# A change to a kernel

A Trainium2 kernel in raw Bass. Each change is traced through the code before it is run; then its result is given, and at the end why.

## The kernel

This version passes the check below. Parts that the changes do not touch are left out, as marked.

~~~python
from contextlib import ExitStack
import concourse.bass as bass
from concourse import mybir
P = 128
ALU = mybir.AluOpType
ACT = mybir.ActivationFunctionType
F32 = mybir.dt.float32
BF16 = mybir.dt.bfloat16
I32 = mybir.dt.int32
U32 = mybir.dt.uint32
AX_X = mybir.AxisListType.X
LOW = -1.0e30
LN_EPS = 1e-5
DEN_EPS = 1e-16
def ge(engine, sem, count):
    if isinstance(count, int) and count <= 0:
        return
    engine.wait_ge(sem, count)
def wait_turn(engine, turn, sems, others=(), steps=1):
    count = engine.snap(turn)
    for sem in sems:
        engine.wait_ge(sem, count + (steps - 1) if steps > 1 else count)
    for sem, other in others:
        ge(engine, sem, other)
    engine.reg_add(turn, turn, steps)
def gnn_ffn(nc, x, src, dst, edge_attr, Wqkv, bqkv, Wk_rpe, bk_rpe, Wq_rpe, bq_rpe,
            gamma, beta, Wr, br, W1, b1, W2, b2, out):
    N, DIM = x.shape
    E, NA = edge_attr.shape
    DH = Wk_rpe.shape[1]
    D = 8
    H = DH // D
    DV = DIM // H
    SCALE = float(D) ** -0.5
    PARTS = 3
    KW = PARTS * DH // 2
    KV = KW + DIM
    KD = DIM // P
    NX, _, HID = W1.shape
    MH = HID // P
    NB = -(-N // P)
    TAIL = N - (NB - 1) * P
    SHIFT = 7
    EP = 125
# ... lines 45 to 51 stand in the diff
    NG = (E + NB * (GS - 1)) // GS
    RING = 4
    NG = -(-NG // RING) * RING
    NSLOT = NG * GS
    F_T, F_S, F_B, F_EA = 0, 1, 2, 3
    AUG = NA + 1
    STK = 6 * AUG
    RW = F_EA + STK // 2
    LEAD = G
    DVA = DV + 1
    AW = H * DVA
# ... lines 63 to 65 left out
    CB = 5
    NCH = NB // CB
    NC = NB * TOP
    NT = (NC * P + NX * (P - 1)) // P
# ... lines 70 to 73 left out
    kv_dram = nc.dram_tensor("kv_table", (N, KV), F32, kind="Internal").ap()
    rec_dram = nc.dram_tensor("sorted_edges", (NSLOT + LEAD, RW), F32, kind="Internal").ap()
    routed_dram = nc.dram_tensor("routed_rows", (NT * P, DIM), F32, kind="Internal").ap()
# ... lines 77 to 81 left out
    with ExitStack() as ctx:
        where = [ctx]
        def sb(name, shape, dt=F32):
            return where[0].enter_context(nc.sbuf_tensor(name, shape, dt))
        def sem(name):
            return ctx.enter_context(nc.semaphore(name))
        bank = [ctx.enter_context(nc.psum_tensor(f"bank{n}", [P, 512], F32)) for n in range(8)]
        ident = sb("ident", [P, P])
        identb = sb("identb", [P, P], BF16)
# ... lines 91 to 93 left out
        zrows = sb("zrows", [P, DIM])
        iotab = sb("iotab", [P, P], BF16)
        blk_i = sb("blk_i", [1, NG], I32)
        xs = sb("xs", [P, NB, DIM])
        q_tab = sb("q_tab", [P, NB, PARTS, DH], BF16)
        acc = sb("acc", [P, NB * AW])
        Wrpe = sb("Wrpe", [STK, 2 * DH], BF16)
        stats = sb("stats", [P, 8])
        mv = sb("mv", [P, NB, 2])
        rstd = sb("rstd", [P, NB])
        std = sb("std", [P, NB])
# ... lines 105 to 109 left out
        s_f = sb("s_f", [EP, EC])
# ... lines 111 to 113 left out
        loB = [sb(f"loB{n}", [EP, TB, P], BF16) for n in range(2)]
        loBT = [sb(f"loBT{n}", [P, TB, P]) for n in range(2)]
# ... lines 116 to 119 left out
        prior = sb("prior", [EP, TB])
        pos = [sb(f"pos{n}", [EP, TB], I32) for n in range(2)]
        recb = [sb(f"recb{n}", [EP, TB, RW]) for n in range(2)]
# ... lines 123 to 133 left out
        Wqkv_s = sb("Wqkv_s", [P, KD, 2 * DH + DIM])
        bias = sb("bias", [P, 2 * DH + DIM])
        wraw = sb("wraw", [STK, 2 * DH])
        wpart = [sb(f"wpart{n}", [STK, 2 * DH], BF16) for n in range(PARTS)]
        wres = sb("wres", [STK, 2 * DH])
        wmask = sb("wmask", [STK, 4])
        wsum = [sb(f"wsum{n}", [STK, 2 * DH]) for n in range(2)]
# ... lines 141 to 150 stand in the diff
        attn = ExitStack()
        where[0] = attn
        rec = [sb(f"rec{n}", [P, G, RW]) for n in range(RING)]
        before = [sb(f"before{n}", [P, 1]) for n in range(RING)]
        kv = [sb(f"kv{n}", [P, G, KV]) for n in range(RING)]
        oh = [sb(f"oh{n}", [P, G, P], BF16) for n in range(2)]
        oh32 = [sb(f"ohw{n}", [P, G, P]) for n in range(RING)]
# ... lines 158 to 160 left out
        eaT = [sb(f"eaT{n}", [STK, GS], BF16) for n in range(2)]
# ... lines 162 to 221 left out
        tle = sb("tle", [BR, NT, NX])
        texp = sb("texp", [BR, NT])
        routing.close()
        where[0] = ffn
        xt = [sb(f"xt{n}", [P, DIM]) for n in range(TR)]
        xtT = [sb(f"xtT{n}", [P, KD, P]) for n in range(TR)]
        hid = [sb(f"hid{n}", [P, HID]) for n in range(TR)]
        hidT = [sb(f"hidT{n}", [P, HID]) for n in range(TR)]
        yt = [sb(f"yt{n}", [P, DIM]) for n in range(TR)]
# ... lines 231 to 237 stand in the diff
            wstk recb_const e1_ready e2_ready eres_ready e3_ready lead_done qk_chain qkp1 qkp2 qkp3 qtab_ready
            qk_done ke_ready prod_done c_ready ct_done fw_ready sm_ready dlt_ready dbuf_ready smt_done diff_ready dT_ready
            f_done fac_ready w_exp w_ready seg_done acc_scaled acc_done init_ready
            ex_w ex_small hb_raw rowc hb_chain hbst_ready prep prep_act norm_ready hnT_done xnT_ready logit_done router router_ready
            route route_pe route_act slot_ready filled zrows_ready sent0 xt_ready0 xt_ready1 xt_ready2 tx_done xt_copied sel_ready
            h_done gelu_done th_done hT_copied y_done y_copied stored0 stored1 stored2
            yg_ready0 yg_ready1 yg_ready2 yg_ready3 yg_ready4 combined out_done""".split()
        S = {}
# ... lines 246 to 251 left out
        def batches(engine, body):
            body(0, 0)
            body(1, 1)
            with engine.Fori(2, NBATCH - 2, 2) as i:
                body(i, 0)
                body(i + 1, 1)
            body(NBATCH - 2, 0)
            body(NBATCH - 1, 1)
        def groups(engine, body):
# ... lines 261 to 265 left out
            for k in range(RING):
                body(NG - RING + k, k, NG // RING - 1)
        def tiles(engine, body):
            for k in range(TR):
                body(k, k, 0)
            with engine.Fori(1, NT // TR - 1) as i:
                for k in range(TR):
                    body(TR * i + k, k, i)
            for k in range(TR):
                body(NT - TR + k, k, NT // TR - 1)
# ... lines 276 to 284 stand in the diff
            sp.dma_start(s_i[:, :], src.rearrange("(p c) -> p c", c=EC)).then_inc(S["in_src"], 16)
            sp.dma_start(t_i[:, :], dst.rearrange("(p c) -> p c", c=EC)).then_inc(S["in_ea"], 16)
            sp.dma_start(xs[:, 0:NB - 1, :], x[0:(NB - 1) * P, :].rearrange("(b p) d -> p b d", p=P)).then_inc(S["in_x"], 16)
            sp.wait_ge(S["init_ready"], 2)
            sp.dma_start(xs[0:TAIL, NB - 1, :], x[(NB - 1) * P:N, :]).then_inc(S["in_x"], 16)
            sp.dma_start(Wqkv_s[:, :, :], Wqkv.rearrange("(k p) n -> p k n", p=P)).then_inc(S["in_w"], 16)
            sp.dma_start(bias[:, :], bqkv.partition_broadcast(P)).then_inc(S["in_w"], 16)
            sp.dma_start(ea_raw[:, :], edge_attr.rearrange("(p c) a -> p (c a)", c=EC)).then_inc(S["in_ea"], 16)
            for n in range(STK // AUG):
                r = n * AUG
                sp.dma_start(wraw[r:r + NA, 0:DH], Wq_rpe).then_inc(S["in_small"], 16)
                sp.dma_start(wraw[r:r + NA, DH:2 * DH], Wk_rpe).then_inc(S["in_small"], 16)
                sp.dma_start(wraw[r + NA:r + AUG, 0:DH], bq_rpe.rearrange("(a n) -> a n", a=1)).then_inc(S["in_small"], 16)
                sp.dma_start(wraw[r + NA:r + AUG, DH:2 * DH], bk_rpe.rearrange("(a n) -> a n", a=1)).then_inc(S["in_small"], 16)
            sp.wait_ge(S["pad_ready"], 4)
# ... lines 300 to 321 stand in the diff
                ge(sp, S["tr_ea"], g - RING + 1)
                ge(sp, S[f"kv_ready{k}"], i * 16 * G)
                for tile, source, a, b in ((rec[k][:, :, :].rearrange("p j r -> p (j r)"), rec_groups, 0, G * RW),
# ... lines 325 to 330 stand in the diff
                sp.dma_start(hb[n * NX:(n + 1) * NX, 0:HID], b1).then_inc(S["hb_raw"], 16)
                sp.dma_start(hb[n * NX:(n + 1) * NX, HID:HB], b2).then_inc(S["hb_raw"], 16)
            sp.dma_start(gamT[:, :], gamma.rearrange("(k p) -> p k", p=P), allow_slow_non_contiguous=True).then_inc(S["ex_small"], 16)
            sp.dma_start(betT[:, :], beta.rearrange("(k p) -> p k", p=P), allow_slow_non_contiguous=True).then_inc(S["ex_small"], 16)
            sp.dma_start(Wr_s[:, :, :], Wr.rearrange("(k p) e -> p k e", p=P)).then_inc(S["ex_small"], 16)
            sp.dma_start(br_s[:, :], br.partition_broadcast(P)).then_inc(S["ex_small"], 16)
            for m in range(MH):
                sp.dma_start(W2s[:, m, :].rearrange("p (e d) -> p e d", d=DIM),
                             W2[:, m * P:(m + 1) * P, :].rearrange("e p d -> p e d")).then_inc(S["ex_w"], 16)
            sp.wait_ge(S["sent0"], 16 * NC)
            sp.wait_ge(S["route"], ROUTE)
            def load_tile(t, k, i):
                ge(sp, S["tx_done"], t - TR + 1)
                sp.dma_start(xt[k][:, :], routed_dram[bass.ds(t * P, P), :]).then_inc(S[f"xt_ready{k}"], 16)
            def store_tile(t, k):
                sp.wait_ge(S["y_copied"], t + 1)
                sp.dma_start(results_dram[bass.ds(t * P, P), :], yt[k][:, :]).then_inc(S[f"stored{k}"], 16)
# ... lines 348 to 448 left out
        def _(dve):
# ... lines 450 to 457 left out
            V.tensor_copy(s_f[:, :], s_i[:, :]).then_inc(S["chain"], 1)
            V.tensor_scalar(pos[0][:, :], s_i[:, 0:TB], 0, None, ALU.logical_shift_right).then_inc(S["chain"], 1)
# ... lines 460 to 465 left out
            V.tensor_copy(b_f[:, :].rearrange("p (a b) -> p a b", a=4), loBT[0][0:EP, 0:4, 0:100].bitcast(I32)).then_inc(S["chain"], 1)
# ... lines 467 to 470 left out
            V.tensor_copy(a_cols, loBT[1][0:EP, 0:4, 0:100].bitcast(I32)).then_inc(S["chain"], 1)
# ... lines 472 to 485 left out
            dve.wait_ge(S["hist"], NBATCH)
            V.tensor_copy(tot[:, :], bank[7][:, 0:NB]).then_inc(S["tot_sb"], 1)
            dve.wait_ge(S["base_mm"], 1)
            V.tensor_scalar(bsum[:, :], bank[7][:, 64:64 + NB], float(GS - 1), None, ALU.add).then_inc(S["chain"], 1)
            dve.wait_ge(S["chain"], 7)
            V.tensor_copy(ngrp_i[:, :], bsum[:, :]).then_inc(S["chain"], 1)
            dve.wait_ge(S["chain"], 8)
            V.tensor_scalar(ngrp_i[:, :], ngrp_i[:, :], GSHIFT, None, ALU.logical_shift_right).then_inc(S["chain"], 1)
            dve.wait_ge(S["chain"], 9)
            V.tensor_copy(ngrp[:, :], ngrp_i[:, :]).then_inc(S["chain"], 1)
            dve.wait_ge(S["chain"], 10)
            V.tensor_tensor_scan(incl[:, :], ngrp[:, :], zrow[:, :], 0.0, ALU.add, ALU.add).then_inc(S["chain"], 1)
            dve.wait_ge(S["chain"], 11)
            V.tensor_tensor(excl[:, :], incl[:, :], ngrp[:, :], ALU.subtract).then_inc(S["chain"], 1)
            dve.wait_ge(S["chain"], 12)
            V.scalar_tensor_tensor(tot[:, :], excl[:, :], float(GS), bank[7][:, 128:128 + NB], ALU.mult, ALU.add)\
                .then_inc(S["base_ready"], 1)
            dve.wait_ge(S["base_ready"], 1)
            V.tensor_scalar(cnt[0][:, 0, :], tot[:, :], float(LEAD), None, ALU.add).then_inc(S["base_ready"], 1)
            V.tensor_tensor(gle[:, :, :], incl[0:1, None, :].to_broadcast([1, NG, NB]), gid[:, :, None].to_broadcast([1, NG, NB]), ALU.is_le).then_inc(S["chain"], 1)
            dve.wait_ge(S["chain"], 13)
# ... lines 507 to 568 stand in the diff
            def counts(i, k):
                dve.wait_ge(S["loB_used"], i + 1)
                ge(dve, S["lk_done"], i)
                for j in range(TB):
                    nxt = cnt[k][:, j + 1, :] if j + 1 < TB else cnt[1 - k][:, 0, :]
                    V.tensor_tensor(nxt, cnt[k][:, j, :], bank[k][:, j * NB:(j + 1) * NB], ALU.add).then_inc(S["cnt_ready"], 1)
                    dve.wait_ge(S["cnt_ready"], i * TB + (j + 1))
            def after_first_part(i, k):
                raw = ea_raw[:, bass.ds(i * (TB * NA), TB * NA)].rearrange("p (j a) -> p j a", a=NA)
                parts = recb[k][:, :, F_EA:RW].bitcast(BF16).rearrange("p j (b a) -> p j b a", a=AUG)
                dve.wait_ge(S["e1_ready"], i + 1)
                V.tensor_tensor(eres[k][:, :, :], raw, parts[:, :, 0, 0:NA], ALU.subtract).then_inc(S["eres_ready"], 1)
            def third_part(i, k):
                parts = recb[k][:, :, F_EA:RW].bitcast(BF16).rearrange("p j (b a) -> p j b a", a=AUG)
                dve.wait_ge(S["e2_ready"], i + 1)
                V.tensor_tensor(parts[:, :, 2, 0:NA], eres[k][:, :, :], parts[:, :, 1, 0:NA], ALU.subtract)\
                    .then_inc(S["e3_ready"], 1)
            def slots(i, k):
                dve.wait_ge(S["sbc_done"], i + 1)
                for j in range(TB):
                    col = s_f[:, i * TB + j:i * TB + j + 1] if isinstance(i, int) else s_f[:, bass.ds(i * TB + j, 1)]
                    V.scalar_tensor_tensor(same[:, j, :], bank[4 + j // 4][0:EP, (j % 4) * P:(j % 4) * P + EP], col,
                                           lower[0:EP, 0:EP], ALU.is_equal, ALU.mult,
                                           accum_out=within[:, j:j + 1]).then_inc(S["within_ready"], 1)
                dve.wait_ge(S["lk_done"], i + 1)
                V.tensor_tensor(picked[:, :, :], bank[6][0:EP, 0:TB * NB].rearrange("p (j a) -> p j a", a=NB),
                                hiA[:, bass.ds(i * TB, TB), :], ALU.mult).then_inc(S["pos_chain"], 1)
                dve.wait_ge(S["pos_chain"], 2 * i + 1)
                V.tensor_reduce(prior[:, :], picked[:, :, :], AX_X, ALU.add).then_inc(S["pos_chain"], 1)
                dve.wait_ge(S["pos_chain"], 2 * i + 2)
# ... lines 599 to 635 stand in the diff
            V.memset(dbuf[:, :], 0.0).then_inc(S["init_ready"], 1)
            dve.wait_ge(S["init_ready"], 4)
            def onehots(g, k, i):
                dve.wait_ge(S[f"rec_ready{k}"], 32 * i + 32)
                ge(dve, S["tr_oh"], g - 1)
# ... lines 641 to 644 left out
                V.tensor_tensor(new[k % 2][:, 1:G], rec[k][:, 1:G, F_S], rec[k][:, 0:G - 1, F_S], ALU.not_equal)
                V.tensor_tensor(new[k % 2][:, 0:1], rec[k][:, 0, F_S:F_S + 1], before[k][:, :], ALU.not_equal).then_inc(S["new_ready"], 1)
# ... lines 647 to 650 left out
            def scores(g, k):
                dve.wait_ge(S["ke_ready"], g + 1)
                for a in range(2):
                    V.tensor_tensor(prod[:, 2 * a:2 * a + 2, :],
                                    bank[3 + a][:, :].rearrange("p (j c) -> p j c", c=2 * DH)[:, :, 0:DH],
                                    ke[:, 2 * a:2 * a + 2, :], ALU.mult).then_inc(S["prod_done"], 1)
                dve.wait_ge(S["prod_done"], 2 * g + 2)
                V.tensor_reduce(cc[k % 2][:, :, :].rearrange("p j h -> p (j h)"),
                                prod[:, :, :].rearrange("p j (h d) -> p (j h) d", d=D), AX_X, ALU.add).then_inc(S["c_ready"], 1)
# ... lines 660 to 726 left out
            def norms(c):
# ... lines 728 to 732 left out
                def moments(table):
# ... lines 734 to 824 left out
            left = hb
            for n in range(PARTS):
                route(V.tensor_copy(hbpart[n][:, :], left[:, :]))
                if n + 1 < PARTS:
                    route(V.tensor_tensor(hbres[n][:, :], left[:, :], hbpart[n][:, :], ALU.subtract))
                    left = hbres[n]
# ... lines 831 to 840 left out
            def choose(t, k):
                ge(dve, S["y_done"], t - TR + 1)
                V.tensor_copy(selw[k][:, :], sel[:, bass.ds(t, 1)].to_broadcast([BR, P])).then_inc(S["sel_ready"], 1)
# ... lines 844 to 847 left out
            def copy_results(t, k, i):
                dve.wait_ge(S["y_done"], t + 1)
                ge(dve, S[f"stored{k}"], 16 * i)
                V.tensor_copy(yt[k][:, :], bank[5 + k][:, 0:DIM]).then_inc(S["y_copied"], 1)
# ... lines 852 to 858 left out
            with dve.Fori(0, NCH) as c:
                for k in range(CB):
                    b = c * CB + k
                    xb = xs[:, bass.ds(b, 1), :].rearrange("p a d -> p (a d)")
                    dve.wait_ge(S[f"yg_ready{k}"], 16 * TOP * (c + 1))
                    V.scalar_tensor_tensor(xb, yg[k][:, 0, :], w0[:, bass.ds(b, 1)], xb, ALU.mult, ALU.add).then_inc(S["combined"], 1)
                    dve.wait_ge(S["combined"], TOP * b + 1)
                    V.scalar_tensor_tensor(xb, yg[k][:, 1, :], w1[:, bass.ds(b, 1)], xb, ALU.mult, ALU.add).then_inc(S["combined"], 1)
# ... lines 867 to 902 stand in the diff
                raw = ea_raw[:, bass.ds(i * (TB * NA), TB * NA)].rearrange("p (j a) -> p j a", a=NA)
                parts = recb[k][:, :, F_EA:RW].bitcast(BF16).rearrange("p j (b a) -> p j b a", a=AUG)
                for b in (0, 3, 5):
                    ins = A.activation(parts[:, :, b, 0:NA], raw, ACT.Copy)
                ins.then_inc(S["e1_ready"], 1)
# ... lines 908 to 918 stand in the diff
                A.activation(ohT[k % 2][:, :], bank[0][:, :].bitcast(BF16)[:, 0:GS], ACT.Copy).then_inc(S["oht_copied"], 1)
                act.wait_ge(S["tr_ea"], g + 1)
                A.activation(eaT[k % 2][:, :], bank[1][0:STK, :].bitcast(BF16)[:, 0:GS], ACT.Copy).then_inc(S["eat_copied"], 1)
                act.wait_ge(S["tr_s"], g + 1)
                ge(act, S["sm_ready"], g - RING + 1)
                A.activation(pen[k][:, 0:GS], bank[2][0:H, :], ACT.Copy).then_inc(S["pen_ready"], 1)
                ge(act, S["seg_done"], g - RING + 1)
                A.activation(oh32[k][:, :, :], oh[k % 2][:, :, :], ACT.Copy).then_inc(S["oh32_ready"], 1)
# ... lines 927 to 933 left out
            def exps(g, k):
                act.wait_ge(S["diff_ready"], g + 1)
                ge(act, S["seg_done"], g - 1)
                A.activation(wv[k % 2][:, :, :, DV], diff[k][:, :, :], ACT.Exp).then_inc(S["w_exp"], 1)
            def factor(g, k):
                act.wait_ge(S["f_done"], g + 1)
                A.activation(fac[k][:, :], bank[6][:, 0:H], ACT.Exp).then_inc(S["fac_ready"], 1)
# ... lines 941 to 960 left out
            def normed_turned(c):
                act.wait_ge(S["hnT_done"], c + 1)
                ge(act, S["logit_done"], c)
                for k in range(KD):
                    A.activation(xnT[:, k, 0:4 * P], bank[k][:, :], ACT.Identity, scale=gamT[:, k:k + 1], bias=betT[:, k:k + 1])
                    ins = A.activation(xnT[:, k, 4 * P:CB * P], bank[2][:, k * P:(k + 1) * P], ACT.Identity,
                                       scale=gamT[:, k:k + 1], bias=betT[:, k:k + 1])
# ... lines 968 to 975 left out
            def copy_tile(t, k):
                act.wait_ge(S["tx_done"], t + 1)
                ge(act, S["h_done"], t - TR + 1)
                for a in range(KD):
                    ins = A.activation(xtT[k][:, a, :], bank[0][:, a * P:(a + 1) * P], ACT.Identity,
                                       scale=gamT[:, a:a + 1], bias=betT[:, a:a + 1])
                ins.then_inc(S["xt_copied"], 1)
            def gelu(t, k):
                act.wait_ge(S["h_done"], t + 1)
                ge(act, S["th_done"], t - TR + 1)
                A.activation(hid[k][:, :], bank[1 + k][:, :], ACT.Gelu).then_inc(S["gelu_done"], 1)
# ... lines 987 to 997 left out
        def _(pe):
            T = nc.tensor
# ... lines 1000 to 1002 left out
            def histogram(i, k):
                pe.wait_ge(S["onehot"], i + 1)
                for j in range(TB):
                    mm = T.matmul(bank[7][:, 0:NB], loB[k][:, j, :],
                                  hiA[:, bass.ds(i * TB + j, 1), :].rearrange("p a n -> p (a n)"),
                                  start=(isinstance(i, int) and i == 0 and j == 0),
                                  stop=(isinstance(i, int) and i == NBATCH - 1 and j == TB - 1), skip_group_check=True)
                mm.then_inc(S["hist"], 1)
            batches(pe, histogram)
            pe.wait_ge(S["consts"], 9)
            pe.wait_ge(S["tot_sb"], 1)
            T.matmul(bank[7][:, 64:64 + NB], ones[:, :], tot[:, :], start=True, stop=True, skip_group_check=True)
# ... lines 1015 to 1064 stand in the diff
                pe.wait_ge(S["loBT_ready"], i + 1)
                pe.wait_ge(S["cnt_ready"], (i + 1) * TB)
                ge(pe, S["pos_chain"], 2 * i)
                for j in range(TB):
# ... lines 1069 to 1093 stand in the diff
            pe.wait_ge(S["qtab_ready"], NB)
            def turn_edges(g, k, i):
                pe.wait_ge(S["oh_ready"], g + 1)
                ge(pe, S["oht_copied"], g)
                for j in range(G):
                    mm = T.transpose(bank[0][:, :].bitcast(BF16)[:, j * P:(j + 1) * P], oh[k % 2][:, j, :], identb[:, :])
                mm.then_inc(S["tr_oh"], 1)
                pe.wait_ge(S[f"rec_ready{k}"], 32 * i + 32)
                ge(pe, S["eat_copied"], g)
                for j in range(G):
                    mm = T.transpose(bank[1][0:STK, :].bitcast(BF16)[:, j * P:(j + 1) * P], rec[k][:, j, F_EA:RW].bitcast(BF16),
                                     identb[:, :])
                mm.then_inc(S["tr_ea"], 1)
                pe.wait_ge(S["newr_ready"], g + 1)
                ge(pe, S["pen_ready"], g)
                for j in range(G):
                    mm = T.transpose(bank[2][0:H, j::G], newr[k % 2][:, j, :], ident[:, :])
                mm.then_inc(S["tr_s"], 1)
            def queries_keys(g, k, i):
# ... lines 1113 to 1117 left out
                for j in range(G):
# ... lines 1119 to 1124 left out
                    for a in range(PARTS):
                        mm = T.matmul(o[:, DH:2 * DH], identb[:, :], kv[k][:, j, 0:KW].bitcast(BF16)[:, a * DH:(a + 1) * DH],
                                      start=False, stop=(a == PARTS - 1), skip_group_check=True)
                mm.then_inc(S["qk_done"], 1)
            def turn_scores(g, k):
                pe.wait_ge(S["c_ready"], g + 1)
                ge(pe, S["fw_ready"], g)
                for j in range(G):
                    mm = T.transpose(bank[5][0:H, j::G], cc[k % 2][:, j, :], ident[:, :])
# ... lines 1134 to 1149 left out
            def segment_sums(g, k):
                pe.wait_ge(S["w_ready"], g + 1)
                ge(pe, S["acc_done"], g)
                for j in range(G):
                    mm = T.matmul(bank[7][:, 0:AW], oh32[k][:, j, :], wv[k % 2][:, j, :, :].rearrange("p h d -> p (h d)"),
# ... lines 1155 to 1178 left out
            def turn_normed(c):
                pe.wait_ge(S["norm_ready"], c + 1)
                ge(pe, S["xnT_ready"], c)
                for k in range(KD):
                    for q in range(CB):
                        o = bank[k][:, q * P:(q + 1) * P] if q < 4 else bank[2][:, k * P:(k + 1) * P]
                        mm = T.transpose(o, hn[:, c * CB + q, k * P:(k + 1) * P], ident[:, :])
                mm.then_inc(S["hnT_done"], 1)
            def logits(c):
                pe.wait_ge(S["xnT_ready"], c + 1)
                ge(pe, S["router"], (c - 1) * (2 * CB + 3) + 1)
                for q in range(CB):
                    for k in range(KD):
                        mm = T.matmul(bank[5][:, q * NX:(q + 1) * NX], xnT[:, k, q * P:(q + 1) * P], Wr_s[:, k, :],
# ... lines 1193 to 1203 left out
            def turn_tile(t, k, i):
                pe.wait_ge(S[f"xt_ready{k}"], 16 * i + 16)
                ge(pe, S["xt_copied"], t)
                for a in range(KD):
                    mm = T.transpose(bank[0][:, a * P:(a + 1) * P], xt[k][:, a * P:(a + 1) * P], ident[:, :])
# ... lines 1209 to 1211 left out
            def hidden(t, k):
# ... lines 1213 to 1217 left out
                for a in range(KD):
                    mm = T.matmul(bank[1 + k][:, :], xtT[k][:, a, :], W1s[:, a, bass.ds(ex * HID, HID)],
                                  start=False, stop=(a == KD - 1))
                mm.then_inc(S["h_done"], 1)
            def turn_hidden(t, k):
                pe.wait_ge(S["gelu_done"], t + 1)
                ge(pe, S["hT_copied"], t)
                for m in range(MH):
                    mm = T.transpose(bank[4][:, m * P:(m + 1) * P], hid[k][:, m * P:(m + 1) * P], ident[:, :])
                mm.then_inc(S["th_done"], 1)
            def output(t, k):
# ... lines 1229 to 1232 left out
                for m in range(MH):
                    mm = T.matmul(bank[5 + k][:, 0:DIM], hidT[k][:, m * P:(m + 1) * P], W2s[:, m, bass.ds(ex * DIM, DIM)],
# ... lines 1235 to 1267 left out
~~~

## The check

Each version is built for the chip and then run in the instruction-level simulator with its race detector on. The run must end, and the outputs must be finite and agree with the reference within bounds. A version can fail by a data race, a semaphore race, a deadlock, NaN or inf, wrong values, a read of memory that it has not written, or a refusal by the build. The simulator fills memory that was never written with NaN and refuses most reads of bytes that still belong to an earlier tile.

## Change 1, to the kernel above

~~~diff
--- before.py
+++ after.py
@@ -45,7 +45,7 @@
     EC = E // EP
     TB = 8
     NBATCH = EC // TB
-    assert EP * EC == E and NBATCH * TB == EC and NBATCH % 2 == 0
+    assert EP * EC == E and NBATCH * TB == EC and NBATCH == 2 * NB
     G = 4
     GS = G * P
     GSHIFT = GS.bit_length() - 1
@@ -141,10 +141,15 @@
         eres = [sb(f"eres{n}", [EP, TB, NA]) for n in range(2)]
         qk32 = sb("qk32", [P, 2 * DH])
         qkres = sb("qkres", [P, 2 * DH])
-        qkp = [sb(f"qkp{n}", [P, PARTS, 2 * DH], BF16) for n in range(2)]
-        xl = [sb(f"xl{n}", [P, DIM]) for n in range(2)]
-        xlT = [sb(f"xlT{n}", [P, DIM]) for n in range(2)]
-        kvrow = [sb(f"kvrow{n}", [P, DIM]) for n in range(2)]
+        qkp = sb("qkp", [P, PARTS, 2 * DH], BF16)
+        xl = sb("xl", [P, DIM])
+        xlT = sb("xlT", [P, DIM])
+        kvrow = sb("kvrow", [P, DIM])
+        srcs = [sb(f"srcs{n}", [EP, TB]) for n in range(2)]
+        off = sb("off", [P, DIM])
+        xsum = sb("xsum", [P, NB])
+        negmean = sb("negmean", [P, NB])
+        xsq = sb("xsq", [P, NB])
         sort.close()
         where[0] = ctx
         W1s = sb("W1s", [P, KD, NX * HID])
@@ -231,7 +236,7 @@
         yg = [sb(f"yg{n}", [P, TOP, DIM]) for n in range(CB)]
         ffn.close()
         names = """in_src in_x in_ea in_w in_small consts identb_ready a_ready onehot hist totals tot_sb base_mm chain base_ready blk_ready
-            pad_ready pad_done lnchain normed xT_done xT_copied qkv_done table_ready kv_stored0 kv_stored1 kv_stored_tail
+            pad_ready pad_done lnchain normed xT_done xT_copied qkv_done table_ready kv_stored src_ready moments
             loB_ready loB_used sbc_done loBT_ready cnt_chain cnt_ready lk_done within_ready within_ready pos_chain pos_ready recb_ready
             scat0 scat1
             rec_ready0 rec_ready1 rec_ready2 rec_ready3 kv_ready0 kv_ready1 kv_ready2 kv_ready3 oh_ready new_ready newr_ready tr_oh tr_ea tr_s oh32_ready oht_copied eat_copied pen_ready
@@ -276,9 +281,9 @@
         def after_sort(engine):
             engine.wait_ge(S["scat0"], 8 * TB * NBATCH)
             engine.wait_ge(S["scat1"], 8 * TB * NBATCH)
-            engine.wait_ge(S["kv_stored0"], 32 * ((NB - 1) // 2))
-            engine.wait_ge(S["kv_stored1"], 32 * ((NB - 1) // 2))
-            engine.wait_ge(S["kv_stored_tail"], 32)
+            engine.wait_ge(S["kv_stored"], 32 * NB)
+            engine.wait_ge(S["wstk"], 2 * PARTS + 5)
+            engine.wait_ge(S["qtab_ready"], NB)
             engine.wait_ge(S["pos_ready"], NBATCH)
         @block.sync
         def _(sp):
@@ -300,22 +305,22 @@
             for f in range(NSLOT // P // PADG):
                 sp.dma_start(rec_fill[f], padrec[:, :, :].rearrange("p j r -> p (j r)")).then_inc(S["pad_done"], 16)
             sp.dma_start(rec_dram[NSLOT:NSLOT + LEAD, :], padrec[0:LEAD, 0, :]).then_inc(S["pad_done"], 16)
-            with sp.Fori(0, (NB - 1) // 2) as i:
-                for k in range(2):
-                    sp.wait_ge(S["qkp3"], 2 * i + k + 1)
-                    sp.dma_start(kv_dram[bass.ds((2 * i + k) * P, P), KW:KV], kvrow[k][:, :]).then_inc(S[f"kv_stored{k}"], 16)
-                    sp.dma_start(kv_dram[bass.ds((2 * i + k) * P, P), 0:KW].bitcast(BF16).rearrange("n (a c) -> n a c", c=DH),
-                                 qkp[k][:, :, DH:2 * DH]).then_inc(S[f"kv_stored{k}"], 16)
+            with sp.Fori(0, NB - 1) as t:
+                sp.wait_ge(S["qkp3"], t + 1)
+                sp.dma_start(kv_dram[bass.ds(t * P, P), KW:KV], kvrow[:, :]).then_inc(S["kv_stored"], 16)
+                sp.dma_start(kv_dram[bass.ds(t * P, P), 0:KW].bitcast(BF16).rearrange("n (a c) -> n a c", c=DH),
+                             qkp[:, :, DH:2 * DH]).then_inc(S["kv_stored"], 16)
             sp.wait_ge(S["qkp3"], NB)
-            sp.dma_start(kv_dram[(NB - 1) * P:N, KW:KV], kvrow[0][0:TAIL, :]).then_inc(S["kv_stored_tail"], 16)
+            sp.dma_start(kv_dram[(NB - 1) * P:N, KW:KV], kvrow[0:TAIL, :]).then_inc(S["kv_stored"], 16)
             sp.dma_start(kv_dram[(NB - 1) * P:N, 0:KW].bitcast(BF16).rearrange("n (a c) -> n a c", c=DH),
-                         qkp[0][0:TAIL, :, DH:2 * DH]).then_inc(S["kv_stored_tail"], 16)
+                         qkp[0:TAIL, :, DH:2 * DH]).then_inc(S["kv_stored"], 16)
             after_sort(sp)
-            sp.dma_start(W1s[:, 0, :].rearrange("p (e h) -> p e h", h=HID), W1[:, 0:P, :].rearrange("e p h -> p e h")).then_inc(S["ex_w"], 16)
-            sp.dma_start(W1s[:, 1, :].rearrange("p (e h) -> p e h", h=HID), W1[:, P:2 * P, :].rearrange("e p h -> p e h")).then_inc(S["ex_w"], 16)
-            sp.wait_ge(S["zrows_ready"], 1)
-            sp.dma_start(routed_dram.rearrange("(t p) d -> p t d", p=P), zrows[:, None, :].to_broadcast([P, NT, DIM]))\
-                .then_inc(S["filled"], 16)
+            def load_ahead():
+                sp.dma_start(W1s[:, 0, :].rearrange("p (e h) -> p e h", h=HID), W1[:, 0:P, :].rearrange("e p h -> p e h")).then_inc(S["ex_w"], 16)
+                sp.dma_start(W1s[:, 1, :].rearrange("p (e h) -> p e h", h=HID), W1[:, P:2 * P, :].rearrange("e p h -> p e h")).then_inc(S["ex_w"], 16)
+                sp.wait_ge(S["zrows_ready"], 1)
+                sp.dma_start(routed_dram.rearrange("(t p) d -> p t d", p=P), zrows[:, None, :].to_broadcast([P, NT, DIM]))\
+                    .then_inc(S["filled"], 16)
             def load_records(g, k, i):
                 ge(sp, S["new_ready"], g - RING + 1)
                 ge(sp, S["oh_ready"], g - RING + 1)
@@ -325,6 +330,8 @@
                                            (before[k][:, :], rec_before, B_S, B_S + 1)):
                     one = source[g][:, a:b] if isinstance(g, int) else source[bass.ds(g, 1)].rearrange("g p r -> (g p) r")[:, a:b]
                     sp.dma_start(tile, one, allow_slow_non_contiguous=True).then_inc(S[f"rec_ready{k}"], 16)
+                if isinstance(g, int) and g == RING - 1:
+                    load_ahead()
             groups(sp, load_records)
             sp.wait_ge(S["acc_done"], NG)
             for n in range(PARTS):
@@ -507,62 +514,30 @@
             V.tensor_reduce(gblk[:, :], gle[:, :, :], AX_X, ALU.add).then_inc(S["chain"], 1)
             dve.wait_ge(S["chain"], 14)
             V.tensor_scalar(blk_i[:, :], gblk[:, :], float(NB - 1), None, ALU.min).then_inc(S["blk_ready"], 1)
-            dve.wait_ge(S["in_x"], 32)
-            for t in range(NB):
-                V.bn_stats(stats[:, 0:6], xs[:, t, :]).then_inc(S["lnchain"], 1)
-                dve.wait_ge(S["lnchain"], 2 * t + 1)
-                V.bn_aggr(mv[:, t, :], stats[:, 0:6]).then_inc(S["lnchain"], 1)
-                dve.wait_ge(S["lnchain"], 2 * t + 2)
-            V.tensor_scalar(std[:, :], mv[:, :, 1], LN_EPS, None, ALU.add).then_inc(S["lnchain"], 1)
-            dve.wait_ge(S["lnchain"], 2 * NB + 2)
+            dve.wait_ge(S["moments"], 2 * NB + 1)
+            V.tensor_scalar(std[:, :], xsq[:, :], 1.0 / DIM, LN_EPS, ALU.mult, ALU.add).then_inc(S["lnchain"], 1)
+            dve.wait_ge(S["lnchain"], 2)
             V.reciprocal(rstd[:, :], std[:, :]).then_inc(S["lnchain"], 1)
-            dve.wait_ge(S["lnchain"], 2 * NB + 3)
             dve.wait_ge(S["in_w"], 32)
             V.tensor_scalar(bias[:, 0:DH], bias[:, 0:DH], SCALE, None, ALU.mult).then_inc(S["lnchain"], 1)
             V.tensor_scalar(Wqkv_s[:, :, 0:DH], Wqkv_s[:, :, 0:DH], SCALE, None, ALU.mult).then_inc(S["lnchain"], 1)
-            dve.wait_ge(S["in_small"], 64 * (STK // AUG))
-            dve.wait_ge(S["recb_const"], 9)
-            for n in range(PARTS):
-                left = wraw if n == 0 else wres
-                V.tensor_copy(wpart[n][:, :], left[:, :]).then_inc(S["wstk"], 1)
-                dve.wait_ge(S["wstk"], 2 * n + 1)
-                V.tensor_tensor(wres[:, :], left[:, :], wpart[n][:, :], ALU.subtract).then_inc(S["wstk"], 1)
-                dve.wait_ge(S["wstk"], 2 * n + 2)
-            V.tensor_scalar(wmask[:, 2:3], wmask[:, 0:1], -1.0, 1.0, ALU.mult, ALU.add).then_inc(S["wstk"], 1)
-            V.tensor_tensor(wmask[:, 3:4], wmask[:, 0:1], wmask[:, 1:2], ALU.subtract).then_inc(S["wstk"], 1)
-            dve.wait_ge(S["wstk"], 2 * PARTS + 2)
-            V.tensor_scalar(wsum[0][:, :], wpart[0][:, :], wmask[:, 2:3], None, ALU.mult).then_inc(S["wstk"], 1)
-            dve.wait_ge(S["wstk"], 2 * PARTS + 3)
-            V.scalar_tensor_tensor(wsum[1][:, :], wpart[1][:, :], wmask[:, 3:4], wsum[0][:, :], ALU.mult, ALU.add).then_inc(S["wstk"], 1)
-            dve.wait_ge(S["wstk"], 2 * PARTS + 4)
-            V.scalar_tensor_tensor(Wrpe[:, :], wpart[2][:, :], wmask[:, 1:2], wsum[1][:, :], ALU.mult, ALU.add).then_inc(S["wstk"], 1)
-            dve.wait_ge(S["lnchain"], 2 * NB + 5)
-            def normalize(t, k):
-                ge(dve, S["xT_done"], t - 1)
-                V.tensor_scalar(xl[k][:, :], xs[:, bass.ds(t, 1), :].rearrange("p a d -> p (a d)"),
-                                mv[:, bass.ds(t, 1), 0], rstd[:, bass.ds(t, 1)],
-                                ALU.subtract, ALU.mult).then_inc(S["normed"], 1)
-            def table(t, k, i):
+            dve.wait_ge(S["lnchain"], 5)
+            def normalize(t):
+                ge(dve, S["xT_done"], t)
+                V.tensor_scalar(xl[:, :], xs[:, bass.ds(t, 1), :].rearrange("p a d -> p (a d)"),
+                                negmean[:, bass.ds(t, 1)], rstd[:, bass.ds(t, 1)],
+                                ALU.add, ALU.mult).then_inc(S["normed"], 1)
+            def projected(t):
                 dve.wait_ge(S["qkv_done"], t + 1)
-                ge(dve, S[f"kv_stored{k}"], 32 * i)
-                ge(dve, S["qkp3"], t)
-                V.tensor_tensor(kvrow[k][:, :], bank[2 + k][:, 2 * DH:2 * DH + DIM], bias[:, 2 * DH:2 * DH + DIM], ALU.add)
-                V.tensor_tensor(qk32[:, :], bank[2 + k][:, 0:2 * DH], bias[:, 0:2 * DH], ALU.add).then_inc(S["table_ready"], 1)
+                ge(dve, S["kv_stored"], 32 * t)
+                V.tensor_tensor(kvrow[:, :], bank[7][:, 2 * DH:2 * DH + DIM], bias[:, 2 * DH:2 * DH + DIM], ALU.add)
+                V.tensor_tensor(qk32[:, :], bank[7][:, 0:2 * DH], bias[:, 0:2 * DH], ALU.add).then_inc(S["table_ready"], 1)
+            def second_rest(t):
                 dve.wait_ge(S["qkp1"], t + 1)
-                V.tensor_tensor(qkres[:, :], qk32[:, :], qkp[k][:, 0, :], ALU.subtract).then_inc(S["qk_chain"], 1)
+                V.tensor_tensor(qkres[:, :], qk32[:, :], qkp[:, 0, :], ALU.subtract).then_inc(S["qk_chain"], 1)
+            def third_rest(t):
                 dve.wait_ge(S["qkp2"], t + 1)
-                V.tensor_tensor(qkp[k][:, 2, :], qkres[:, :], qkp[k][:, 1, :], ALU.subtract).then_inc(S["qkp3"], 1)
-            normalize(0, 0)
-            normalize(1, 1)
-            table(0, 0, 0)
-            normalize(2, 0)
-            table(1, 1, 0)
-            with dve.Fori(1, (NB - 1) // 2) as i:
-                normalize(2 * i + 1, 1)
-                table(2 * i, 0, i)
-                normalize(2 * i + 2, 0)
-                table(2 * i + 1, 1, i)
-            table(NB - 1, 0, (NB - 1) // 2)
+                V.tensor_tensor(qkp[:, 2, :], qkres[:, :], qkp[:, 1, :], ALU.subtract).then_inc(S["qkp3"], 1)
             def lo_onehot(i, k):
                 ge(dve, S["loB_used"], i - 1)
                 onehot(i, k).then_inc(S["loB_ready"], 1)
@@ -599,37 +574,46 @@
                 dve.wait_ge(S["within_ready"], TB * (i + 1))
                 ge(dve, S[f"scat{k}"], (i - k) * (8 * TB))
                 V.tensor_tensor(pos[k][:, :], prior[:, :], within[:, :], ALU.add).then_inc(S["pos_ready"], 1)
+            def pair(i):
+                more = not isinstance(i, int) or i + 1 < NB
+                lo_onehot(2 * i + 1, 1)
+                counts(2 * i, 0)
+                projected(i)
+                slots(2 * i, 0)
+                after_first_part(2 * i, 0)
+                third_part(2 * i, 0)
+                second_rest(i)
+                if more:
+                    lo_onehot(2 * i + 2, 0)
+                counts(2 * i + 1, 1)
+                if more:
+                    normalize(i + 1)
+                slots(2 * i + 1, 1)
+                after_first_part(2 * i + 1, 1)
+                third_part(2 * i + 1, 1)
+                third_rest(i)
+            normalize(0)
             lo_onehot(0, 0)
-            lo_onehot(1, 1)
-            after_first_part(0, 0)
-            counts(0, 0)
-            third_part(0, 0)
-            slots(0, 0)
-            lo_onehot(2, 0)
-            after_first_part(1, 1)
-            counts(1, 1)
-            third_part(1, 1)
-            slots(1, 1)
-            with dve.Fori(1, NBATCH // 2 - 1) as i:
-                lo_onehot(2 * i + 1, 1)
-                after_first_part(2 * i, 0)
-                counts(2 * i, 0)
-                third_part(2 * i, 0)
-                slots(2 * i, 0)
-                lo_onehot(2 * i + 2, 0)
-                after_first_part(2 * i + 1, 1)
-                counts(2 * i + 1, 1)
-                third_part(2 * i + 1, 1)
-                slots(2 * i + 1, 1)
-            lo_onehot(NBATCH - 1, 1)
-            after_first_part(NBATCH - 2, 0)
-            counts(NBATCH - 2, 0)
-            third_part(NBATCH - 2, 0)
-            slots(NBATCH - 2, 0)
-            after_first_part(NBATCH - 1, 1)
-            counts(NBATCH - 1, 1)
-            third_part(NBATCH - 1, 1)
-            slots(NBATCH - 1, 1)
+            pair(0)
+            with dve.Fori(1, NB - 1) as i:
+                pair(i)
+            pair(NB - 1)
+            dve.wait_ge(S["in_small"], 64 * (STK // AUG))
+            dve.wait_ge(S["recb_const"], 9)
+            for n in range(PARTS):
+                left = wraw if n == 0 else wres
+                V.tensor_copy(wpart[n][:, :], left[:, :]).then_inc(S["wstk"], 1)
+                dve.wait_ge(S["wstk"], 2 * n + 1)
+                V.tensor_tensor(wres[:, :], left[:, :], wpart[n][:, :], ALU.subtract).then_inc(S["wstk"], 1)
+                dve.wait_ge(S["wstk"], 2 * n + 2)
+            V.tensor_scalar(wmask[:, 2:3], wmask[:, 0:1], -1.0, 1.0, ALU.mult, ALU.add).then_inc(S["wstk"], 1)
+            V.tensor_tensor(wmask[:, 3:4], wmask[:, 0:1], wmask[:, 1:2], ALU.subtract).then_inc(S["wstk"], 1)
+            dve.wait_ge(S["wstk"], 2 * PARTS + 2)
+            V.tensor_scalar(wsum[0][:, :], wpart[0][:, :], wmask[:, 2:3], None, ALU.mult).then_inc(S["wstk"], 1)
+            dve.wait_ge(S["wstk"], 2 * PARTS + 3)
+            V.scalar_tensor_tensor(wsum[1][:, :], wpart[1][:, :], wmask[:, 3:4], wsum[0][:, :], ALU.mult, ALU.add).then_inc(S["wstk"], 1)
+            dve.wait_ge(S["wstk"], 2 * PARTS + 4)
+            V.scalar_tensor_tensor(Wrpe[:, :], wpart[2][:, :], wmask[:, 1:2], wsum[1][:, :], ALU.mult, ALU.add).then_inc(S["wstk"], 1)
             after_sort(dve)
             for n in range(RING):
                 V.memset(pen[n][:, GS:GS + 1], 0.0)
@@ -867,36 +851,45 @@
         @block.scalar
         def _(act):
             A = nc.scalar
-            act.wait_ge(S["lnchain"], 2 * NB + 1)
+            act.wait_ge(S["in_x"], 32)
+            with act.Fori(0, NB) as t:
+                A.activation(off[:, :], xs[:, bass.ds(t, 1), :].rearrange("p a d -> p (a d)"), ACT.Copy,
+                             accum_out=xsum[:, bass.ds(t, 1)]).then_inc(S["moments"], 1)
+                act.wait_ge(S["moments"], t + 1)
+            A.activation(negmean[:, :], xsum[:, :], ACT.Copy, scale=-1.0 / DIM).then_inc(S["moments"], 1)
+            act.wait_ge(S["moments"], NB + 1)
+            with act.Fori(0, NB) as t:
+                A.activation(off[:, :], xs[:, bass.ds(t, 1), :].rearrange("p a d -> p (a d)"), ACT.Square,
+                             bias=negmean[:, bass.ds(t, 1)], accum_out=xsq[:, bass.ds(t, 1)]).then_inc(S["moments"], 1)
+                act.wait_ge(S["moments"], t + NB + 2)
+            act.wait_ge(S["lnchain"], 1)
             A.activation(std[:, :], std[:, :], ACT.Sqrt).then_inc(S["lnchain"], 1)
-            def copy_xT(t, k):
+            def copy_xT(t):
                 act.wait_ge(S["xT_done"], t + 1)
-                ge(act, S["qkv_done"], t - 1)
-                A.activation(xlT[k][:, :], bank[k][:, 0:DIM], ACT.Copy).then_inc(S["xT_copied"], 1)
-            def table_parts(t, k, i):
+                ge(act, S["qkv_done"], t)
+                A.activation(xlT[:, :], bank[3][:, 0:DIM], ACT.Copy).then_inc(S["xT_copied"], 1)
+            def first_part(t):
                 act.wait_ge(S["table_ready"], t + 1)
-                ge(act, S[f"kv_stored{k}"], 32 * i)
-                A.activation(qkp[k][:, 0, :], qk32[:, :], ACT.Copy).then_inc(S["qkp1"], 1)
+                ge(act, S["kv_stored"], 32 * t)
+                A.activation(qkp[:, 0, :], qk32[:, :], ACT.Copy).then_inc(S["qkp1"], 1)
+            def second_part(t):
                 act.wait_ge(S["qk_chain"], t + 1)
-                A.activation(qkp[k][:, 1, :], qkres[:, :], ACT.Copy).then_inc(S["qkp2"], 1)
+                A.activation(qkp[:, 1, :], qkres[:, :], ACT.Copy).then_inc(S["qkp2"], 1)
+            def keep_queries(t):
                 act.wait_ge(S["qkp3"], t + 1)
-                A.activation(q_tab[:, bass.ds(t, 1), :, :].rearrange("p t a c -> p (t a) c"), qkp[k][:, :, 0:DH], ACT.Copy)\
+                A.activation(q_tab[:, bass.ds(t, 1), :, :].rearrange("p t a c -> p (t a) c"), qkp[:, :, 0:DH], ACT.Copy)\
                     .then_inc(S["qtab_ready"], 1)
-            copy_xT(0, 0)
-            copy_xT(1, 1)
-            table_parts(0, 0, 0)
-            copy_xT(2, 0)
-            table_parts(1, 1, 0)
-            with act.Fori(1, (NB - 1) // 2) as i:
-                copy_xT(2 * i + 1, 1)
-                table_parts(2 * i, 0, i)
-                copy_xT(2 * i + 2, 0)
-                table_parts(2 * i + 1, 1, i)
-            table_parts(NB - 1, 0, (NB - 1) // 2)
             act.wait_ge(S["in_ea"], 32)
+            act.wait_ge(S["recb_const"], 9)
+            act.wait_ge(S["chain"], 6)
             def batch(i, k):
+                ge(act, S["sbc_done"], i - 1)
+                A.activation(srcs[k][:, :], s_f[:, bass.ds(i * TB, TB)], ACT.Copy).then_inc(S["src_ready"], 1)
+                act.wait_ge(S["loB_used"], i + 1)
+                ge(act, S["lk_done"], i - 1)
+                A.activation(loBT[k][:, :, 0:EP], bank[2][:, :].bitcast(BF16).rearrange("p (j e) -> p j e", e=P)[:, :, 0:EP],
+                             ACT.Copy).then_inc(S["loBT_ready"], 1)
                 ge(act, S[f"scat{k}"], (i - k) * (8 * TB))
-                ge(act, S["sbc_done"], i - 1)
                 A.activation(recb[k][:, :, F_T:F_T + 1].rearrange("p j r -> p (j r)").bitcast(I32), t_i[:, bass.ds(i * TB, TB)], ACT.Copy)
                 A.activation(recb[k][:, :, F_S:F_S + 1].rearrange("p j r -> p (j r)"), s_f[:, bass.ds(i * TB, TB)], ACT.Copy)
                 A.activation(recb[k][:, :, F_B:F_B + 1].rearrange("p j r -> p (j r)"), b_f[:, bass.ds(i * TB, TB)], ACT.Copy)
@@ -908,11 +901,19 @@
                 act.wait_ge(S["eres_ready"], i + 1)
                 A.activation(parts[:, :, 1, 0:NA], eres[k][:, :, :], ACT.Copy).then_inc(S["e2_ready"], 1)
                 A.activation(parts[:, :, 4, 0:NA], eres[k][:, :, :], ACT.Copy).then_inc(S["recb_ready"], 1)
-                act.wait_ge(S["loB_used"], i + 1)
-                ge(act, S["lk_done"], i - 1)
-                A.activation(loBT[k][:, :, 0:EP], bank[2 + k][:, :].bitcast(BF16).rearrange("p (j e) -> p j e", e=P)[:, :, 0:EP],
-                             ACT.Copy).then_inc(S["loBT_ready"], 1)
-            batches(act, batch)
+            def pair(i):
+                batch(2 * i, 0)
+                first_part(i)
+                batch(2 * i + 1, 1)
+                second_part(i)
+                if not isinstance(i, int) or i + 1 < NB:
+                    copy_xT(i + 1)
+                keep_queries(i)
+            copy_xT(0)
+            pair(0)
+            with act.Fori(1, NB - 1) as i:
+                pair(i)
+            pair(NB - 1)
             def turned(g, k):
                 act.wait_ge(S["tr_oh"], g + 1)
                 ge(act, S["qk_done"], g - 1)
@@ -1015,50 +1016,38 @@
             T.matmul(bank[7][:, 128:128 + NB], upper[:, :], tot[:, :], start=True, stop=True,
                      skip_group_check=True).then_inc(S["base_mm"], 1)
             pe.wait_ge(S["in_w"], 32)
-            def turn_x(t, k):
+            def turn_x(t):
                 pe.wait_ge(S["normed"], t + 1)
-                ge(pe, S["xT_copied"], t - 1)
+                ge(pe, S["xT_copied"], t)
                 for a in range(KD):
-                    mm = T.transpose(bank[k][:, a * P:(a + 1) * P], xl[k][:, a * P:(a + 1) * P], ident[:, :])
+                    mm = T.transpose(bank[3][:, a * P:(a + 1) * P], xl[:, a * P:(a + 1) * P], ident[:, :])
                 mm.then_inc(S["xT_done"], 1)
-            def project(t, k):
+            def project(t):
                 pe.wait_ge(S["xT_copied"], t + 1)
-                ge(pe, S["table_ready"], t - 1)
+                ge(pe, S["table_ready"], t)
                 for a in range(KD):
-                    mm = T.matmul(bank[2 + k][:, :], xlT[k][:, a * P:(a + 1) * P], Wqkv_s[:, a, :],
+                    mm = T.matmul(bank[7][:, :], xlT[:, a * P:(a + 1) * P], Wqkv_s[:, a, :],
                                   start=(a == 0), stop=(a == KD - 1))
                 mm.then_inc(S["qkv_done"], 1)
-            turn_x(0, 0)
-            turn_x(1, 1)
-            project(0, 0)
-            turn_x(2, 0)
-            project(1, 1)
-            with pe.Fori(1, (NB - 1) // 2) as i:
-                turn_x(2 * i + 1, 1)
-                project(2 * i, 0)
-                turn_x(2 * i + 2, 0)
-                project(2 * i + 1, 1)
-            project(NB - 1, 0)
             pe.wait_ge(S["identb_ready"], 2)
             pe.wait_ge(S["base_ready"], 2)
-            pe.wait_ge(S["table_ready"], NB)
             def tile_counts(i, k):
                 pe.wait_ge(S["loB_ready"], i + 1)
                 ge(pe, S["cnt_ready"], (i - 1) * TB)
-                ge(pe, S["loBT_ready"], i - 1)
+                ge(pe, S["loBT_ready"], i)
                 for j in range(TB):
                     T.matmul(bank[k][:, j * NB:(j + 1) * NB], loB[k][:, j, :],
                              hiA[:, bass.ds(i * TB + j, 1), :].rearrange("p a n -> p (a n)"),
                              start=True, stop=True, skip_group_check=True)
                 for j in range(TB):
-                    mm = T.transpose(bank[2 + k][:, :].bitcast(BF16)[:, j * P:j * P + EP], loB[k][:, j, :], identb[0:EP, 0:EP])
+                    mm = T.transpose(bank[2][:, :].bitcast(BF16)[:, j * P:j * P + EP], loB[k][:, j, :], identb[0:EP, 0:EP])
                 mm.then_inc(S["loB_used"], 1)
             def spread_sources(i, k):
                 ge(pe, S["within_ready"], i * TB)
-                pe.wait_ge(S["e1_ready"], i + 1)
+                pe.wait_ge(S["src_ready"], i + 1)
                 for j in range(TB):
                     mm = T.matmul(bank[4 + j // 4][0:EP, (j % 4) * P:(j % 4) * P + EP],
-                                  recb[k][:, j, F_S:F_S + 1].to_broadcast([EP, EP]), ident[0:EP, 0:EP],
+                                  srcs[k][:, j:j + 1].to_broadcast([EP, EP]), ident[0:EP, 0:EP],
                                   start=True, stop=True, skip_group_check=True)
                 mm.then_inc(S["sbc_done"], 1)
             def look_up(i, k):
@@ -1069,25 +1058,25 @@
                     mm = T.matmul(bank[6][0:EP, j * NB:(j + 1) * NB], loBT[k][:, j, 0:EP], cnt[k][:, j, :],
                                   start=True, stop=True, skip_group_check=True)
                 mm.then_inc(S["lk_done"], 1)
+            def pair(i):
+                more = not isinstance(i, int) or i + 1 < NB
+                tile_counts(2 * i + 1, 1)
+                project(i)
+                look_up(2 * i, 0)
+                spread_sources(2 * i + 1, 1)
+                if more:
+                    tile_counts(2 * i + 2, 0)
+                look_up(2 * i + 1, 1)
+                if more:
+                    turn_x(i + 1)
+                    spread_sources(2 * i + 2, 0)
+            turn_x(0)
             tile_counts(0, 0)
             spread_sources(0, 0)
-            tile_counts(1, 1)
-            look_up(0, 0)
-            spread_sources(1, 1)
-            tile_counts(2, 0)
-            look_up(1, 1)
-            spread_sources(2, 0)
-            with pe.Fori(1, NBATCH // 2 - 1) as i:
-                tile_counts(2 * i + 1, 1)
-                look_up(2 * i, 0)
-                spread_sources(2 * i + 1, 1)
-                tile_counts(2 * i + 2, 0)
-                look_up(2 * i + 1, 1)
-                spread_sources(2 * i + 2, 0)
-            tile_counts(NBATCH - 1, 1)
-            look_up(NBATCH - 2, 0)
-            spread_sources(NBATCH - 1, 1)
-            look_up(NBATCH - 1, 1)
+            pair(0)
+            with pe.Fori(1, NB - 1) as i:
+                pair(i)
+            pair(NB - 1)
             after_sort(pe)
             pe.wait_ge(S["wstk"], 2 * PARTS + 5)
             pe.wait_ge(S["blk_ready"], 1)
~~~

### Trace

1. Hunks, in order.
- Assert becomes `NBATCH == 2 * NB`.
- `qkp`, `xl`, `xlT`, `kvrow` go from two copies to one; `srcs`, `off`, `xsum`, `negmean`, `xsq` are new.
- Semaphores: one `kv_stored` replaces three; `src_ready` and `moments` are added.
- `after_sort` waits on `kv_stored`, `wstk` and `qtab_ready`.
- SP: the kv store loop runs per tile; the W1s and zero-row loads move into `load_ahead`, after record load 3.
- DVE: bn_stats is removed, the weight split moves after the sort, and table work is woven into `pair`.
- ACT: moments by accumulation, loBT copied early from bank 2, and the same weaving.
- PE: transposed x in bank 3, projection in bank 7, loBT transposes all in bank 2, sources spread from `srcs`.

2. Does the assert hold? `loBT[0][0:EP, 0:4, 0:100]` viewed as four by 100 fills b_f, so EC is 400 and NBATCH is 50. The assert needs NB = 25. The old halved loops needed NB odd, and `NCH = NB // CB` suggests a multiple of 5. Also `64 + NB` must stay below 128. N is not printed; 25 is consistent, and TB*NB = 200 columns fits a bank.

3. Moments. The first loop increments 1..NB, each trip waiting on `t + 1`, so the rewrite of `off` is ordered. negmean makes NB+1 and is awaited. The square loop waits on `t + NB + 2`, which equals NB+1+(t+1). DVE waits on `2 * NB + 1`, the exact total. lnchain: std gives 1, ACT waits on 1 and Sqrt gives 2, reciprocal 3, bias 4, Wqkv 5, and DVE waits on 5. xs is covered by `in_x` 32, both loads. The Trainium skill gives ACTIVATE as func(scale*in+bias), with pointer bias and an accumulator output, so the operands are legal. Sum of squares over DIM plus eps is the variance plus eps, and `ALU.add` of negmean is the subtraction.

4. Single `qk32` and `kvrow`. projected(t) writes kvrow after `kv_stored` 32t. Is qk32 safe without the removed `qkp3` wait? For t≥1, `kv_stored` 32t follows SP's wait for qkp3 ≥ t, so third_rest(t-1) is finished, and with it first_part and second_rest of t-1. For t=0 there is no earlier user.

5. Single `qkp`. Part 0 is rewritten by first_part(t) after `kv_stored` 32t, so the store has read it; ACT's own keep_queries(t-1) comes earlier, and ACT's wait on `eres_ready` in batch(2t), which DVE raises after ACT's later `e1_ready`, covers its read. Part 2 is rewritten by DVE third_rest(t), while ACT's keep_queries(t-1) reads it: third_rest waits on `qkp2` t+1, incremented later on ACT than that read. Part 1's reader is third_rest(t-1), already covered by kv_stored.

6. `kv_stored` as a DMA count. Two stores share it, but both increments of tile t are awaited by projected(t+1) before qkp3 t+2 can let the next pair start. All waits are for the full 32t, so a partial mix of pairs cannot satisfy one. The tail brings the total to 32·NB, as `after_sort` asks.

7. xl, xlT and banks 3 and 7. normalize(t) waits `xT_done` t; turn_x(t) waits `xT_copied` t; copy_xT(t) waits `qkv_done` t; project(t) waits `table_ready` t, whose increment follows the kvrow read of bank 7 on the same DVE queue. Could project(0) meet DVE's histogram reads of bank 7? PE waits on `base_ready` 2, after the scan that reads column 128, and normalize(0) is later still.

8. Bank 2, now shared by both parities. tile_counts(i) waits `loBT_ready` i, so the copy for i-1 is complete before rewriting. loBT[k] waits on lk_done i-1, which covers look_up(i-2). srcs[k] waits on sbc_done i-1, covering spread_sources(i-2). Counts in banks 0/1 keep `cnt_ready` (i-1)*8.

9. Does the first pair deadlock?
- PE: turn_x(0), counts(0), spread(0) needing src_ready 1, counts(1) needing loBT_ready 1, project(0), look_up(0).
- ACT: copy_xT(0), then batch(0) issues srcs before waiting `loB_used` 1; loBT follows, then e1, then a wait on eres 1.
- DVE: lo(1), counts(0), projected(0), slots(0), eres 1, e2 wait, then second_rest(0) wants qkp1 1. ACT reaches first_part(0) right after batch(0).
- PE spread(1) needs src_ready 2, the head of batch(1); counts(2) needs loBT_ready 2; look_up(1) needs cnt_ready 16 from DVE counts(1). DVE's normalize(1) precedes slots(1), so turn_x(1) has input.
- ACT finishes batch(1) once eres 2 arrives, then qkp2 1, releasing third_rest(0).

10. Pair join. PE stops at spread(2) for src_ready 3. ACT gets there after copy_xT(1), satisfied by turn_x(1) issued before spread(2), and keep_queries(0), satisfied by third_rest(0), which needs no more PE work. Middle trip i=10: DVE projected(10) needs qkv_done 11; PE reaches project(10) after counts(21), which needs loB_ready 22 (lo(21), earlier on DVE) and loBT_ready 21, from ACT batch(20) before its eres wait. `scat0` for batch 20 is 20·64 = 1280, ten earlier batches of 128. The last trip, i=24, drops lo(50), normalize(25), tile_counts(50), turn_x(25), spread(50) and copy_xT(25) on matching engines, so no wait is unmet.

11. recb order. slots now runs before after_first_part; they share no written buffer. eres[k] rewritten for i follows e1_ready i+1, later on ACT than both ACT reads of batch i-2. ACT lost its indirect ordering behind the table work; direct waits `recb_const` 9 and `chain` 6 replace it. bsum is the seventh chain increment (DVE waits on 7 after it), so s_f and b_f come within the first six.

12. Weight split at the end. wstk reaches 6, then 8, 9, 10, 11 = 2·PARTS+5; the inner waits match. `wraw` and `wpart` may lie under later attention buffers, so `after_sort` adds wstk 11, and qtab_ready NB for the qkp reads. Scatter counts and pos_ready cover the remaining printed users.

13. `load_ahead`. It fires at integer g = 3; the last groups start at NG-4, far above 3 with 50000 edges. W1s may reuse sort space, but SP passed `after_sort` first. zrows_ready is waited for later than before, so the printed code adds no dependency of it on SP. The GpSimd scatter and gather code is left out.

14. The forecast is a pass. The riskiest new access is DVE's rewrite of the single `qkp` part 2 against ACT's keep_queries; `dve.wait_ge(S["qkp2"], t + 1)` closes it through ACT's in-order queue. Remaining doubt: unseen GpSimd lines, and builder treatment of register-addressed accumulator outputs.

Verdict before the run: it passes the check (chance of passing: 80 in 100).

### Result

The version passed the check.

## Why change 1 passed

A near version failed with a data race:

~~~text
RaceCondition: Single-core race (core 0)
WRITE(recb0) without proper synchronization with prior op WRITE(recb0) which is Pool instruction #18, but this WRITE is only synchronized with Pool instructions through #14.
Prior Instruction I-397 :  PL Memset out=[dt.float32@recb0_set:[[480, 125], [1, 480]]] mode=Const constant=0  update:S[recb_const]++1
Current Instruction I-3030 : ACT Activation out=[dt.int32@recb0_set:[[480, 125], [60, 8]]] in=[dt.int32@t_i_set:[[400, 125], [1, 8]], 0, 1, 0] func=ActivationFunctionType.Copy 
~~~

From that version to this one:

~~~diff
--- before.py
+++ after.py
@@ -881,4 +881,6 @@
                     .then_inc(S["qtab_ready"], 1)
             act.wait_ge(S["in_ea"], 32)
+            act.wait_ge(S["recb_const"], 9)
+            act.wait_ge(S["chain"], 6)
             def batch(i, k):
                 ge(act, S["sbc_done"], i - 1)
~~~

The place most easily broken is ACT's first write to `recb`. The kernel before change 1 protected it only indirectly: DVE ran `dve.wait_ge(S["recb_const"], 9)` in the weight split ahead of `normalize`. ACT's batches came after the table work, which depended on `normalize` through `normed`, `xT_done` and `table_ready`.

Change 1 moves the weight split, with that wait, behind DVE's last `pair`. Nothing printed ahead of ACT's first `batch` then covers Pool's fills of `recb`, so ACT needs its own `act.wait_ge(S["recb_const"], 9)`.

The near version lacked that line. Its message names the pair: Pool's Memset I-397 of `recb0`, Pool instruction #18, which increments `recb_const`; and ACT's Activation I-3030 copying `t_i` into `recb0`, synchronized with Pool only through #14. The deciding rule, from the message and the Trainium skill, is that engines run unordered unless a semaphore orders them.

The same diff adds `act.wait_ge(S["chain"], 6)`, which the message does not concern. By the printed lines it is implied already: ACT waits for `lnchain` 1, incremented after DVE waits for `chain` 14. No run with only one of the two waits is shown.

On a chip. No chip run of this version is shown, and a pass in the simulator leaves that open.

The trace in hindsight. The forecast was right. Step 11 decided it, naming the lost indirect order and the `recb_const` wait that replaces it, though not Pool's memsets; step 14 ranked `qkp` part 2 as riskier.

Step 5, "Part 1's reader is third_rest(t-1)": SP's store and `keep_queries` read part 1 too; `kv_stored` covers the store, and second_part's wait on `qk_chain`, which DVE raises after ACT's later `qkp1`, covers `keep_queries`.

Step 7, "the scan that reads column 128": the reader is the `scalar_tensor_tensor` that increments `base_ready`.

Step 11, "and chain 6 replace it": the order behind `chain` was not lost, since `lnchain` 1 follows `chain` 14.

Steps 11 to 13 relied partly on left-out lines for the chain count, the remaining sort users and GpSimd. The pass settles, in the simulator, step 14's doubt about register-addressed accumulator outputs.

To carry over. When a block that contains a semaphore wait is moved later on one engine, list the other engines that were ordered by that wait only through what this engine signalled after it, and check that each still has a wait, on that semaphore or on a signal that follows it, before its first access to the guarded buffer.
